# A change to a kernel

A Trainium2 kernel in raw Bass. Each change is traced through the code before it is run; then its result is given, and at the end why.

## The inputs

From the reference program:

~~~python
kernel_name = 'mk_decoder_postln_d1_seqx_r8_eb2bc0'
~~~

The reference program's inputs, by name, type and shape:

~~~text
x: float32 [2, 256, 512]
ctx_4096: float32 [2, 512, 512]
L0_attn_w_attn: float32 [512, 1536]
L0_attn_b_attn: float32 [1536]
L0_attn_w_proj: float32 [512, 512]
L0_attn_b_proj: float32 [512]
L0_xattn_Wq: float32 [512, 4096]
L0_xattn_Wk: float32 [512, 1024]
L0_xattn_Wv: float32 [512, 1024]
L0_xattn_Wo: float32 [4096, 512]
L0_xattn_q_norm_w: float32 [128]
L0_xattn_k_norm_w: float32 [128]
L0_ffn_up: float32 [16, 32, 128]
L0_ffn_down: float32 [16, 128, 32]
L0_ffn_perm: int32 [512]
~~~

## The kernel

This version passes the check below. Parts that the changes do not touch are left out, as marked.

~~~python
from contextlib import ExitStack
import concourse.bass as bass
from concourse import mybir
P = 128
ALU = mybir.AluOpType
ACT = mybir.ActivationFunctionType
AX = mybir.AxisListType
F32 = mybir.dt.float32
F32R = mybir.dt.float32r
I32 = mybir.dt.int32
B, S, D = 2, 256, 512
TOK = B * S
TT = TOK // P
KT = D // P
C = 512
CT = C // P
# ... lines 17 to 21 left out
XH, KVH, HD = 32, 8, 128
GRP = XH // KVH
KEYS = C + S
KTL = KEYS // P
HALF = KEYS // 2
X_SCALE = float(HD) ** -0.5
RMS_EPS = 1e-6
FH, FD, FM = 16, 32, 128
HPT = P // FD
def three_passes(nc, out, a_hi, a_lo, b_hi, b_lo, first, last):
    nc.tensor.matmul(out, a_hi, b_hi, start=first, stop=False)
    nc.tensor.matmul(out, a_hi, b_lo, start=False, stop=False)
    return nc.tensor.matmul(out, a_lo, b_hi, start=False, stop=last)
def f32(ap):
    return ap.bitcast(F32)
class Tensors:
    def __init__(self, nc, ctx):
        self.nc, self.ctx = nc, ctx
    def sb(self, name, shape, dt=F32):
        return self.ctx.enter_context(self.nc.sbuf_tensor(name, shape, dt))
    def sem(self, name):
        return self.ctx.enter_context(self.nc.semaphore(name))
HB = SA_HEADS * B
PER_TILE = P // SA_DIM
LT = S // P
# ... lines 47 to 52 stand in the diff
    order = [("S", 0), ("W", 5), ("V", 0), ("E", (0, 0)), ("V", 1), ("E", (0, 1)), ("V", 2), ("E", (0, 2)), ("CT", 0), ("CX", 0), ("V", 3),
             ("E", (0, 3)), ("R", (0, 0)), ("W", 6), ("R", (0, 1))]
    q = 0
    def parts(count):
        nonlocal q
        for _ in range(count):
            n, r = divmod(q, PARTS)
            if r in (1, 3) and n >= 1:
                order.append(("KT", (n - 1, r // 2)))
            if r == 5 and n + 1 < B * CT:
                order.append(("CT", n + 1))
            order.append(("part", (n, r)))
            if r in (1, 3) and n >= 1:
                order.append(("KX", (n - 1, r // 2)))
            if r == 5 and n + 1 < B * CT:
                order.append(("CX", n + 1))
            q += 1
# ... lines 70 to 105 left out
    order += [("Y", 2), ("Y", 3), ("LN", 2)]
    parts(1)
    order += [("X1", 2), ("LN", 3)]
    parts(1)
# ... lines 110 to 119 stand in the diff
    with ExitStack() as ctx:
        t = Tensors(nc, ctx)
        xT_hi, xT_lo = k.x1_hi, k.x1_lo
# ... lines 123 to 131 stand in the diff
        cols = t.sb("cols", [P, NCOLS])
        nw = t.sb("nw", [P, 1])
        even = t.sb("even", [P, 1])
        odd = t.sb("odd", [P, 1])
# ... lines 136 to 144 stand in the diff
        rinv = t.sb("rinv_self", [P, 2, QUAD, 2])
        stats = t.sb("stats1", [P, TT, 6])
# ... lines 147 to 154 stand in the diff
        k_ms = t.sb("k_ms", [P, KVH])
# ... lines 156 to 163 stand in the diff
        w_in = [t.sem(f"w_in{i}") for i in range(KT)]
# ... lines 165 to 168 left out
        qk_ps, q_out, k_out = t.sem("qk_ps"), t.sem("q_out"), t.sem("k_out")
# ... lines 170 to 173 left out
        p_made, rinv_made, norm_made = t.sem("p_made_self"), t.sem("rinv_made_self"), t.sem("norm_made_self")
# ... lines 175 to 181 left out
        ct_ps, ct_hi, ct_lo = t.sem("ct_ps"), t.sem("ct_hi"), t.sem("ct_lo")
# ... lines 183 to 189 stand in the diff
        block = ctx.enter_context(nc.Block())
        ORDER = order_of_work()
        GH = KVH // 2
        RING, GROUPS = (4, 7), (5, 6)
# ... lines 194 to 201 stand in the diff
                continue
            place[what, a] = at, before[at]
            before[at] = what, a
        def bank_of(what, a):
            if what == "part":
                a = (a[0], a[1] - a[1] % 2)
# ... lines 208 to 213 stand in the diff
        def split_of(p, i):
            if p < 7:
                return w_hi[:, SLOT[p], i, :], w_lo[:, SLOT[p], i, :]
            return k.wq_hi[:, i, :], k.wq_lo[:, i, :]
        @block.sync
        def _(sp):
# ... lines 220 to 247 left out
            for n in range(ROWS):
# ... lines 249 to 254 left out
                if n == B * CT + LT:
                    sp.wait_ge(k_store, 16 * n)
# ... lines 257 to 263 stand in the diff
        @block.gpsimd
        def _(pool):
            nc.gpsimd.memset(ident[:], 0.0).then_inc(const, 1)
            nc.gpsimd.iota(rel, [[1, S]], base=-P, channel_multiplier=-1,
# ... lines 268 to 303 left out
            for what, a in ORDER:
# ... lines 305 to 312 left out
                elif what == "part":
                    n, r = a
                    if r in (3, 5) and n < ROWS:
                        g = r // 2 - 1
# ... lines 317 to 322 stand in the diff
                        .then_inc(rstd_made, 1)
        @block.scalar
        def _(act):
            def weights_hi(p, i):
                act.wait_ge(w_in[i], 16 * (p + 1))
                nc.scalar.activation(split_of(p, i)[0], w_raw[:, i, :], ACT.Copy).then_inc(w_his, 1)
# ... lines 329 to 332 left out
            def exponentials(c, i):
                act.wait_ge(s_half, QUAD * c + i + 1)
                act.wait_ge(s_out, QUAD * c + i + 1)
                for qt, (a, e) in enumerate(((0, P), (P, 3 * P))):
                    nc.scalar.activation(s_sb[:, c % 2, i, a:e], s_sb[:, c % 2, i, a:e], ACT.Exp,
                                         bias=nm[:, c % 2, i, qt:qt + 1], scale=-1.0,
                                         accum_out=rsum[:, c % 2, i, qt:qt + 1]).then_inc(p_made, 1)
            def attention_hi(n):
                b, m, _ = QUADS[2 * n]
                act.wait_ge(o_ps, n + 1)
                nc.scalar.activation(xT_hi[:, m, b * S:(b + 1) * S], bank[:, bank_of("PV", n), 0:S], ACT.Identity,
                                     bias=cols[:, 2 * KT + m:2 * KT + m + 1]).then_inc(at_hi, 1)
            def keys_transposed(n, g):
                act.wait_ge(kt_ps, 2 * n + g + 1)
                if n >= 1:
                    act.wait_ge(k_store, 16 * n)
# ... lines 349 to 354 stand in the diff
                    act.wait_ge(g_ps, 4 * n + g + 1)
                    if n >= 1:
                        act.wait_ge(kt_ps, 2 * n + g - 1)
                    nc.scalar.activation(k_rows[:, w, :].rearrange("p h e -> p (h e)"),
                                         bank[:, bank_of("part", (n, 2 * g)), :], ACT.Copy).then_inc(kg_out, 1)
# ... lines 360 to 388 left out
            for what, a in ORDER:
# ... lines 390 to 413 left out
                elif what == "part":
                    part(*a)
                elif what == "XT":
                    act.wait_ge(x1t_ps, a + 1)
# ... lines 418 to 426 stand in the diff
            nc.vector.memset(minus_half[:], -0.5).then_inc(mask, 1)
# ... lines 428 to 431 left out
            nc.vector.tensor_scalar(odd[:], even[:], -1.0, -SA_SCALE, ALU.mult, ALU.add).then_inc(mask, 1)
# ... lines 433 to 438 left out
                nc.vector.tensor_tensor(cT_lo[:, n % 2, :, :], bank[:, bank_of("CT", n), :].rearrange("p (k t) -> p k t", k=KT),
                                        f32(cT_hi[:, n % 2, :, :]), ALU.subtract).then_inc(ct_lo, 1)
# ... lines 441 to 453 left out
            def take_transposed(c, i):
                if c == 0 and i == 0:
                    dve.wait_ge(xb_made, TT)
                dve.wait_ge(pt_ps, QUAD * c + i + 1)
                nc.vector.tensor_copy(pT[:, c % 2, i, :], bank[:, bank_of("T", (c, i)), 0:3 * P]).then_inc(pt_out, 1)
            def attention_lo(n):
                b, m, _ = QUADS[2 * n]
                w = slice(b * S, (b + 1) * S)
                dve.wait_ge(at_hi, n + 1)
# ... lines 463 to 477 stand in the diff
                    g = r // 2 - 1
                    dve.wait_ge(ksq_made, 2 * n + g + 1)
                    nc.vector.tensor_reduce(k_ss[:, GH * g:GH * (g + 1)], k_sq[:], AX.X, ALU.add).then_inc(kss_made, 1)
                    w = slice(GH * g, GH * (g + 1))
# ... lines 482 to 494 stand in the diff
                                        f32(xT_hi[:, :, tokens(j)]), ALU.subtract).then_inc(xt_lo, 1)
# ... lines 496 to 511 left out
            for what, a in ORDER:
# ... lines 513 to 527 left out
                elif what == "LN":
# ... lines 529 to 536 left out
                    nc.vector.tensor_scalar(var[:, a:a + 1], mv[:, a, 1:2], LN_EPS, None, ALU.add).then_inc(var_made, 1)
                elif what == "XT":
                    dve.wait_ge(x1t_hi, a + 1)
                    nc.vector.tensor_tensor(xT_lo[:, :, tokens(a)],
                                            bank[:, bank_of("XT", a), :].rearrange("p (k t) -> p k t", k=KT),
                                            f32(xT_hi[:, :, tokens(a)]), ALU.subtract).then_inc(x1t_lo, 1)
                elif what == "X1":
# ... lines 544 to 550 stand in the diff
                        nc.vector.tensor_tensor_reduce(out=k.q_sq[:, a, w], in0=bank[:, a, w], in1=k.q[:, a, w],
                                                       scale=1.0, scalar=0.0, op0=ALU.mult, op1=ALU.add,
                                                       accum_out=k.q_ss[:, a * GRP + g:a * GRP + g + 1])\
                            .then_inc(ss_part, 1)
        @block.tensor
        def _(pe):
            def drained(what, a):
                held, i = place[what, a][1]
                if held == "V":
                    pe.wait_ge(v_out, 2 * (i + 1))
                elif held == "T":
                    pe.wait_ge(pt_out, QUAD * i[0] + i[1] + 1)
                elif held == "PV":
                    pe.wait_ge(at_lo, i + 1)
                elif held == "CT":
                    pe.wait_ge(ct_lo, i + 1)
                elif held == "KT":
# ... lines 568 to 579 stand in the diff
                for i in range(KT):
                    last = nc.tensor.transpose(bank[:, j, tokens(i)], x[:, j, i * P:(i + 1) * P], ident[:])
# ... lines 582 to 606 left out
            def scores(c):
                b, m, odds = QUADS[c]
                keys = kT_odd if odds else kT_even
                if c >= 1:
                    pe.wait_ge(s_out, QUAD * c)
                if c < NQ // 2:
                    pe.wait_ge(k_out, m + 1)
                    pe.wait_ge(k_odd_out, m + 1)
                for qt in range(LT):
                    for i in range(QUAD):
                        r = slice(32 * i, 32 * (i + 1))
                        last = nc.tensor.matmul(bank[:, i, qt * P:(2 * qt + 1) * P],
                                                qT[r, m, b * S + qt * P:b * S + (qt + 1) * P],
                                                keys[r, m, b * S:b * S + (qt + 1) * P], start=True, stop=True)
                        if qt == LT - 1:
                            last.then_inc(s_ps, 1)
# ... lines 623 to 626 left out
                    last = nc.tensor.transpose(bank[:, bank_of("T", (c, i)), tokens(j)], s_sb[:, c % 2, i, tokens(j)], ident[:])
# ... lines 628 to 645 left out
                    last = nc.tensor.transpose(bank[:, bank_of("CT", n), tokens(i)], c_raw[:, tokens(i)], ident[:])
# ... lines 647 to 651 left out
                    last = nc.tensor.transpose(bank[:, bank_of("KT", (n, g)), tokens(h)], k_rows[:, GH * g + h, :], ident[:])
# ... lines 653 to 677 left out
            for what, a in ORDER:
# ... lines 679 to 700 left out
                elif what == "XT":
                    pe.wait_ge(x1_made, a + 1)
                    drained("XT", a)
                    for i in range(KT):
                        last = nc.tensor.transpose(bank[:, bank_of("XT", a), tokens(i)], x[:, a, i * P:(i + 1) * P], ident[:])
                    last.then_inc(x1t_ps, 1)
                elif what == "Q":
                    pe.wait_ge(x1t_lo, a + 1)
# ... lines 709 to 720 stand in the diff
FILLERS = ((("W", 2), ("QT", 2), ("QT", 3), ("W", 3)),
           (("Q", 0), None, None, ("Q", 1)),
           (("Q", 2), ("QT", 0), ("QT", 1), ("W", 0)),
# ... lines 724 to 728 left out
class Turn:
    BEFORE = 2
    EACH = UNITS * KTL + 2 * TT + TT
    def __init__(self, i, first=False, more=True, ahead=True):
        self.i, self.first, self.more, self.ahead = i, first, more, ahead
        begin, shift = (self.BEFORE, 0) if first else (self.BEFORE - 2 + self.EACH * i, self.BEFORE - 2)
        shift = self.BEFORE if first else shift
        self.use, self.bank = {}, {}
# ... lines 737 to 756 left out
        order = [("T", 0), ("S", 0), ("T", 1), f[0], f[1], ("T", 2), ("O", 0), ("S", 1), ("T", 3), ("O", 1),
                 ("S", 2), ("T", 4), ("O", 2), ("S", 3), ("T", 5), ("O", 3), f[2], f[3], ("O", 4), ("O", 5)]
# ... lines 759 to 763 left out
        order = [("T", 0), ("T", 1), ("E", 0), f[0], f[1], ("T", 2), ("T", 3), ("E", 1), ("T", 4), ("E", 2),
                 ("T", 5), ("E", 3), f[2], f[3], ("O", 0)]
        return [e for e in order if e is not None and (e[0] != "E" or self.scored(s))]
    def vector_order(self, s):
        f = self.fillers(s)
        order = [("T", 0), ("M", 0), ("T", 1), ("I", 0), f[0], f[1], ("T", 2), ("M", 1), ("T", 3), ("M", 2), ("I", 1),
# ... lines 770 to 772 left out
        return [e for e in order if e is not None and (e[0] not in "MI" or self.scored(s))]
assert Turn.EACH % RING == 0
def cross_attention(nc, d, k):
# ... lines 776 to 784 stand in the diff
        wo_raw = t.sb("wo_raw", [P, GRP, D])
# ... lines 786 to 820 stand in the diff
                                                       t.sem("x2_made"))
# ... lines 822 to 833 left out
        def first_bank(use):
            return 4 + use % RING
# ... lines 836 to 842 left out
        def columns(b):
            return slice(2 * b * GRP, 2 * (b + 1) * GRP)
        @block.sync
        def _(sp):
            wq_view = d["Wq"].rearrange("(k p) (h n) -> h p k n", p=P, n=D)
            wo_view = d["Wo"].rearrange("(h g p) n -> h p g n", p=HD, g=GRP)
            def load_keys(b, i):
                sp.dma_start(k_raw[b][:], k.kT_dram[i, :, b * KEYS:(b + 1) * KEYS]).then_inc(k_in[b], 16)
            def load_values(b, i):
                sp.dma_start(v_raw[:, b, :], k.v_dram[i, :, b * KEYS:(b + 1) * KEYS]).then_inc(v_in[b], 16)
            def load_wq(i):
# ... lines 854 to 863 stand in the diff
            sp.wait_ge(k_split, 2)
            load_keys(0, 1)
            sp.wait_ge(v_split, 2)
            load_values(0, 1)
            sp.wait_ge(k_split, 4)
            load_keys(1, 1)
            sp.wait_ge(wq_split, PIECE)
# ... lines 871 to 896 left out
        def _(pool):
# ... lines 898 to 922 left out
            def inverse_rms(b, i):
                pool.wait_ge(ms_made, 2 * i + b - 1)
                nc.gpsimd.tensor_tensor(q_inv[:, columns(b)], q_ms[:, columns(b)], minus_half[:, columns(b)], ALU.pow)\
                    .then_inc(inv_made, 1)
            def norm(n, s):
# ... lines 928 to 940 stand in the diff
            nc.gpsimd.tensor_tensor(q_inv[:, columns(1)], q_ms[:, columns(1)], minus_half[:, columns(1)], ALU.pow)\
                .then_inc(first_inv, 1)
            pool.wait_ge(first_q_ps, 2)
# ... lines 944 to 1006 left out
        def _(act):
# ... lines 1008 to 1010 left out
            def split_queries(tt, use, at):
                act.wait_ge(ring_full, use + 1)
                nc.scalar.activation(qT_hi[:, :, tt * P:(tt + 1) * P], bank[:, at, :].rearrange("p (g t) -> p g t", g=GRP),
                                     ACT.Copy).then_inc(qt_his, 1)
            def exponentials(n, u, j, at):
                s = UT * (u % 2) + j
                act.wait_ge(nm_made, n + 1)
# ... lines 1018 to 1031 stand in the diff
            def body(turn):
                i = turn.i
# ... lines 1034 to 1052 left out
        def _(dve):
# ... lines 1054 to 1072 left out
            def split_queries(tt, i, at):
                dve.wait_ge(qt_his, TT * i + tt + 1)
                w = slice(tt * P, (tt + 1) * P)
                nc.vector.tensor_tensor(qT_lo[:, :, w], bank[:, at, :].rearrange("p (g t) -> p g t", g=GRP),
                                        f32(qT_hi[:, :, w]), ALU.subtract).then_inc(ring_out, 1)
            def shift(n, u, j, at):
                s = UT * (u % 2) + j
                dve.wait_ge(s_full, n + 1)
                nc.vector.reduce_max(mx[:, s:s + 1], bank[:, at:at + 2, 0:HALF], AX.XY)\
                    .then_inc(mx_made, 1)
                dve.wait_ge(mx_made, n + 1)
                nc.vector.tensor_scalar(nm[:, s:s + 1], mx[:, s:s + 1], q_rms[:, column(u, j)], -1.0,
                                        ALU.mult, ALU.mult).then_inc(nm_made, 1)
            def invert_sum(n, u, j):
                s = UT * (u % 2) + j
                dve.wait_ge(exp_made, n + 1)
                nc.vector.reciprocal(rinv[:, s:s + 1], rsum[:, s:s + 1]).then_inc(rinv_made, 1)
# ... lines 1090 to 1104 stand in the diff
                nc.vector.bn_aggr(k.mv[:, 0, i, :], k.stats[:, i, :]).then_inc(x_mv, 1)
                dve.wait_ge(x_mv, i + 1)
                nc.vector.tensor_scalar(k.var[:, i:i + 1], k.mv[:, 0, i, 1:2], LN_EPS, None, ALU.add).then_inc(var_made, 1)
            def normalise(i):
# ... lines 1109 to 1122 stand in the diff
                    w = slice(g * HD, (g + 1) * HD)
                    nc.vector.tensor_tensor_reduce(out=q_sq[:, 2 + r, w], in0=bank[:, FIRST_Q[r], w], in1=q[:, 2 + r, w],
                                                   scale=1.0, scalar=0.0, op0=ALU.mult, op1=ALU.add,
                                                   accum_out=q_ss[:, (2 + r) * GRP + g:(2 + r) * GRP + g + 1])\
                        .then_inc(first_ss, 1)
            dve.wait_ge(first_ss, 2 * GRP)
# ... lines 1129 to 1176 left out
        def _(pe):
# ... lines 1178 to 1186 left out
            def transposed_queries(tt, i, use, at, first=False):
                if not first:
                    pe.wait_ge(q_out, TT * i + tt + 1 - TT)
                elif tt >= 2:
                    pe.wait_ge(first_q_out, tt - 1)
                if not (first and use < RING):
                    ring_free(use)
# ... lines 1194 to 1204 stand in the diff
                        last = nc.tensor.matmul(bank[:, at + c, 0:HALF], a_hi[:, g, w],
                                                k_part[:, b, c * HALF:(c + 1) * HALF], start=start, stop=stop)
                last.then_inc(s_full, 1)
            def output(tt, i, use, at):
                pe.wait_ge(o_out, UNITS * i + 2 * (tt // 2) + 2)
                w = slice(tt * P, (tt + 1) * P)
                ring_free(use)
                for g in range(GRP):
# ... lines 1213 to 1231 stand in the diff
                    u, b = (s + 1) % UNITS, s // 2
                    for what, a in turn.tensor_order(s):
                        use, at = turn.use.get((s, what, a)), turn.bank.get((s, what, a))
                        if what == "S":
                            if turn.first and s == 0 and a < 2:
                                pe.wait_ge(first_ss, GRP * (a + 1))
# ... lines 1238 to 1282 left out
def feed_forward(nc, d, k):
    with ExitStack() as ctx:
# ... lines 1285 to 1289 left out
        xT_hi = t.sb("x2T_hi", [P, KT, TOK], F32R)
        xT_lo = t.sb("x2T_lo", [P, KT, TOK], F32R)
# ... lines 1292 to 1298 left out
        shift = t.sb("ln_shift", [P, TT])
        yT_hi = t.sb("yT_hi", [P, KT, TOK], F32R)
        yT_lo = t.sb("yT_lo", [P, KT, TOK], F32R)
        x, bank, ident, gather, scatter = k.x, k.bank, k.ident, k.gather, k.scatter
# ... lines 1303 to 1316 left out
        def tokens(j):
            return slice(j * P, (j + 1) * P)
# ... lines 1319 to 1413 left out
        def _(pe):
# ... lines 1415 to 1487 left out
            scatter_group(2, range(TT))
# ... lines 1489 to 1494 stand in the diff
        k = Kept()
        k.x = t.sb("x_rows", [P, TT, D])
        k.x1_hi = t.sb("x1_hi", [P, KT, TOK], F32R)
        k.x1_lo = t.sb("x1_lo", [P, KT, TOK], F32R)
        k.wq_raw = t.sb("wq_raw", [P, KT, D])
        k.wq_hi = t.sb("wq_hi", [P, KT, D], F32R)
        k.wq_lo = t.sb("wq_lo", [P, KT, D], F32R)
        k.q = t.sb("q_rows", [P, TT, D])
        k.q_sq = t.sb("q_sq", [P, TT, D])
        k.k_raw0 = t.sb("xk_raw0", [P, KEYS])
        k.k_in = [t.sem("xk_in0"), t.sem("xk_in1")]
        k.k_store, k.v_store = t.sem("k_store"), t.sem("v_store")
        k.q_ss = t.sb("q_ss", [P, TT * GRP])
        k.q_ms = t.sb("q_ms", [P, TT * GRP])
        k.q_inv = t.sb("q_inv", [P, TT * GRP])
        k.q_rms = t.sb("q_rms", [P, TT * GRP])
        k.minus_half = t.sb("minus_half", [P, TT * GRP])
# ... lines 1512 to 1514 left out
        k.rstd = t.sb("rstd", [P, 2 * TT])
        k.gather = k.wq_hi
        k.scatter = k.wq_lo
        k.ident = t.sb("ident", [P, P])
# ... lines 1519 to 1526 stand in the diff
        "Wv": "L0_xattn_Wv", "Wo": "L0_xattn_Wo", "q_norm": "L0_xattn_q_norm_w", "k_norm": "L0_xattn_k_norm_w",
# ... lines 1528 to 1541 left out
~~~

## The check

Each version is built for the chip and then run in the instruction-level simulator with its race detector on. The run must end, and the outputs must be finite and agree with the reference within bounds. A version can fail by a data race, a semaphore race, a deadlock, NaN or inf, wrong values, a read of memory that it has not written, or a refusal by the build. The simulator fills memory that was never written with NaN and refuses most reads of bytes that still belong to an earlier tile.

## Change 1, to the kernel above

~~~diff
--- before.py
+++ after.py
@@ -47,6 +47,7 @@
 ROWS = B * (CT + LT)
 PARTS = 8
 QUAD = 4
+UT = 4
 QUADS = [(b, m, odd) for b in range(B) for m in range(KT) for odd in range(2)]
 NQ = len(QUADS)
 def order_of_work():
@@ -110,10 +111,30 @@
     order += [("XT", 2), ("X1", 3)]
     parts(max(0, (B * CT + 2) * PARTS - q))
     order += [("XT", 3), ("W", 8)]
-    parts(ROWS * PARTS - q)
+    parts(2)
     order.append(("Q", 0))
-    parts(5)
-    order.append(("Q", 1))
+    parts(2)
+    order += [("Q", 1), ("QM", 0)]
+    for i in range(2):
+        parts(1)
+        order.append(("QT", i))
+    parts(2)
+    order.append(("QM", 1))
+    parts(2)
+    order.append(("KS", 0))
+    for j in range(UT):
+        order.append(("XS", j))
+        parts(1)
+        order.append(("XM", j))
+        if j > 0:
+            order.append(("XI", j - 1))
+        order.append(("XE", j))
+    parts(1)
+    order.append(("XI", UT - 1))
+    parts(max(0, ROWS * PARTS - q))
+    parts(4)
+    order.append(("Q", 2))
+    parts(1)
     assert q == ROWS * PARTS + 5
     return order
 def self_attention_and_keys(nc, d, k):
@@ -123,9 +144,9 @@
         w_raw = k.wq_raw
         w_hi = t.sb("w_hi", [P, 4, KT, D], F32R)
         w_lo = t.sb("w_lo", [P, 4, KT, D], F32R)
+        qT, kT_even, kT_odd, bias, s_sb, pT, cT_hi, cT_lo = k.of_first_stage
         SLOT = (0, 1, 2, 3, 0, 1, 2)
         ON_VECTOR, ON_POOL = (0, 1, 2, 4, 6, 8), (3, 5, 7)
-        kT_odd = t.sb("kT_odd", [P, KT, TOK])
         padded = [v[:].rearrange("p t (g e) -> p t g e", e=2 * SA_DIM) for v in (k.q_sq, k.q)]
         NCOLS = 3 * KT + 2
         col_rows = t.sb("col_rows", [NCOLS, P])
@@ -136,9 +157,6 @@
         even_bias = t.sb("even_bias", [P, KT])
         minus_half = k.minus_half
         c_raw, rel = k.k_raw0[:, 0:D], k.k_raw0[:, D:D + S]
-        bias = t.sb("alibi", [P, QUAD, S])
-        s_sb = t.sb("s_self", [P, 2, QUAD, 3 * P])
-        pT = t.sb("pT_self", [P, 2, QUAD, 3 * P])
         proj_bias = pT[:, 0, 0:2, :].rearrange("p i t -> p (i t)")[:, 0:D]
         nm = t.sb("nm_self", [P, 2, QUAD, 2])
         rsum = t.sb("rsum_self", [P, 2, QUAD, 2])
@@ -147,8 +165,6 @@
         mv = t.sb("mv1", [P, TT, 2])
         var = t.sb("var1", [P, TT])
         rstd = t.sb("rstd1", [P, TT])
-        cT_hi = t.sb("cT_hi", [P, 2, KT, P], F32R)
-        cT_lo = t.sb("cT_lo", [P, 2, KT, P], F32R)
         k_rows = t.sb("k_rows", [P, KVH, HD])
         k_sq = t.sb("k_sq", [P, KVH // 2, HD])
         k_ss = t.sb("k_ss", [P, KVH])
@@ -156,8 +172,6 @@
         k_inv = t.sb("k_inv", [P, KVH])
         kT_st = t.sb("kT_st", [P, KVH, P])
         v_st = t.sb("v_st", [P, KVH, HD])
-        qT = t.sb("qT", [P, KT, TOK])
-        kT_even = t.sb("kT_even", [P, KT, TOK])
         x, bank, ident = k.x, k.bank, k.ident
         bias_in, proj_bias_in = t.sem("bias_in"), t.sem("proj_bias_in")
         x_in = [t.sem(f"x_in{j}") for j in range(TT)]
@@ -183,7 +197,7 @@
         g_ps = t.sem("group_ps")
         kg_out, ksq_made, kss_made, kms_made = t.sem("kg_out"), t.sem("ksq_made"), t.sem("kss_made"), t.sem("kms_made")
         kinv_made, knrm_made = t.sem("kinv_made"), t.sem("knrm_made")
-        vg_out = t.sem("vg_out")
+        vg_out, vg_late = t.sem("vg_out"), t.sem("vg_late")
         kt_ps, kt_out = t.sem("kt_ps"), t.sem("kt_out")
         q_ps, q_rows_out, ss_part = t.sem("q_ps_cross"), t.sem("q_rows_out"), t.sem("ss_part1")
         k_store, v_store = k.k_store, k.v_store
@@ -194,8 +208,8 @@
         before = {4: ("V", 0), 7: ("V", 3), 5: ("V", 1), 6: ("V", 2)}
         place = {}
         for what, a in ORDER:
-            if what in ("T", "PV", "CT", "KT", "XT"):
-                at = RING[sum(1 for e in place if e[0] in ("T", "PV", "CT", "KT", "XT")) % 2]
+            if what in ("T", "PV", "CT", "KT", "XT", "QT"):
+                at = RING[sum(1 for e in place if e[0] in ("T", "PV", "CT", "KT", "XT", "QT")) % 2]
             elif what == "Y" or what == "part" and a[1] % 2 == 0 and a[0] < ROWS:
                 at = GROUPS[sum(1 for e in place if e[0] in ("Y", "part")) % 2]
             else:
@@ -208,6 +222,11 @@
             return place[what, a][0]
         def tokens(j):
             return slice(j * P, (j + 1) * P)
+        def half_keys(p):
+            return slice(p * HALF, (p + 1) * HALF)
+        def first_tile(j):
+            g, tt = j // 2, j % 2
+            return g, tt, slice(tt * GRP + g, tt * GRP + g + 1)
         def rows_of(n):
             b, j = (n % B, n // B) if n < B * CT else ((n - B * CT) // LT, CT + (n - B * CT) % LT)
             return b * KTL + j
@@ -257,7 +276,10 @@
                     sp.wait_ge(bias_made, QUAD * NQ)
                     sp.wait_ge(ct_ps, B * CT)
                     sp.dma_start(k.k_raw0[:], k.kT_dram[0, :, 0:KEYS]).then_inc(k.k_in[0], 16)
-                sp.wait_ge(vg_out, 2 * n + 2)
+                    sp.wait_ge(v_store, 16 * n)
+                    sp.dma_start(k.v_raw[:, 0, :], k.v_dram[0, :, 0:KEYS]).then_inc(k.v_in[0], 16)
+                sp.wait_ge(vg_out, n + 1)
+                sp.wait_ge(vg_late, n + 1)
                 sp.dma_start(v_view[:, :, rows_of(n), :], v_st[:]).then_inc(v_store, 16)
                 sp.wait_ge(kt_out, 2 * n + 2)
                 sp.dma_start(k_view[:, :, rows_of(n), :], kT_st[:]).then_inc(k_store, 16)
@@ -317,6 +339,17 @@
                         w = slice(GH * g, GH * (g + 1))
                         pool.wait_ge(kms_made, 2 * n + g + 1)
                         nc.gpsimd.tensor_tensor(k_inv[:, w], k_ms[:, w], minus_half[:, w], ALU.pow).then_inc(kinv_made, 1)
+                        pool.wait_ge(kinv_made, 2 * n + g + 1)
+                        nc.gpsimd.tensor_tensor(k_rows[:, w, :], k_rows[:, w, :], k_inv[:, w].rearrange("p (h a) -> p h a", a=1)
+                                                .to_broadcast([P, GH, HD]), ALU.mult).then_inc(knrm_made, 1)
+                elif what == "QM" and a == 0:
+                    pool.wait_ge(k.first_ms, 1)
+                    nc.gpsimd.tensor_tensor(k.q_inv[:, 0:2 * GRP], k.q_ms[:, 0:2 * GRP], minus_half[:, 0:2 * GRP], ALU.pow)\
+                        .then_inc(k.first_inv, 1)
+                elif what == "XI":
+                    pool.wait_ge(k.rinv_made, a + 1)
+                    nc.gpsimd.tensor_scalar(k.prob[:, a, :], k.prob[:, a, :], k.rinv[:, a:a + 1], 1.0, ALU.mult, ALU.mult)\
+                        .then_inc(k.prob_made, 1)
                 elif what == "LN":
                     pool.wait_ge(var_made, a + 1)
                     nc.gpsimd.tensor_tensor(rstd[:, a:a + 1], var[:, a:a + 1], minus_half[:, 0:1], ALU.pow)\
@@ -349,6 +382,12 @@
                 nc.scalar.activation(kT_st[:, GH * g:GH * (g + 1), :].rearrange("p h e -> p (h e)"),
                                      bank[:, bank_of("KT", (n, g)), :], ACT.Copy, scale=nw[:]).then_inc(kt_out, 1)
             def part(n, r):
+                if r == 0 and n >= 1:
+                    act.wait_ge(g_ps, 4 * n)
+                    if n >= 2:
+                        act.wait_ge(v_store, 16 * (n - 1))
+                    nc.scalar.activation(v_st[:, GH:KVH, :].rearrange("p h e -> p (h e)"),
+                                         bank[:, bank_of("part", (n - 1, 6)), :], ACT.Copy).then_inc(vg_late, 1)
                 if r in (2, 4) and n < ROWS:
                     g = r // 2 - 1
                     w = slice(GH * g, GH * (g + 1))
@@ -418,9 +457,25 @@
                     nc.scalar.activation(xT_hi[:, :, tokens(a)],
                                          bank[:, bank_of("XT", a), :].rearrange("p (k t) -> p k t", k=KT), ACT.Copy)\
                         .then_inc(x1t_hi, 1)
-                elif what == "Q":
+                elif what == "Q" and a < 2:
                     act.wait_ge(q_ps, a + 1)
                     nc.scalar.activation(k.q[:, a, :], bank[:, a, :], ACT.Copy).then_inc(q_rows_out, 1)
+                elif what == "QT":
+                    act.wait_ge(k.ring_full, a + 1)
+                    nc.scalar.activation(k.qT_hi[:, :, tokens(a)],
+                                         bank[:, bank_of("QT", a), :].rearrange("p (g t) -> p g t", g=GRP), ACT.Copy)\
+                        .then_inc(k.qt_his, 1)
+                elif what == "KS":
+                    act.wait_ge(k.k_in[0], 16)
+                    for p in range(2):
+                        nc.scalar.activation(k.k_hi[:, 0, half_keys(p)], k.k_raw0[:, half_keys(p)], ACT.Copy)\
+                            .then_inc(k.first_hi, 1)
+                elif what == "XE":
+                    act.wait_ge(k.nm_made, a + 1)
+                    at = 2 * (a % 2)
+                    nc.scalar.activation(k.prob[:, a, :].rearrange("p (a e) -> p a e", a=2), bank[:, at:at + 2, 0:HALF],
+                                         ACT.Exp, bias=k.nm[:, a:a + 1], scale=k.q_rms[:, first_tile(a)[2]],
+                                         accum_out=k.rsum[:, a:a + 1]).then_inc(k.exp_made, 1)
         @block.vector
         def _(dve):
             nc.vector.memset(even[:], 0.0).then_inc(mask, 1)
@@ -463,15 +518,13 @@
                 nc.vector.scalar_tensor_tensor(out=xT_lo[:, m, w], in0=bank[:, bank_of("PV", n), 0:S],
                                                scalar=cols[:, 2 * KT + m:2 * KT + m + 1], in1=f32(xT_hi[:, m, w]),
                                                op0=ALU.add, op1=ALU.subtract).then_inc(at_lo, 1)
-            def take_values(n, g):
-                dve.wait_ge(g_ps, 4 * n + g + 3)
+            def take_values(n):
+                dve.wait_ge(g_ps, 4 * n + 3)
                 if n >= 1:
                     dve.wait_ge(v_store, 16 * n)
-                nc.vector.tensor_copy(v_st[:, GH * g:GH * (g + 1), :].rearrange("p h e -> p (h e)"),
-                                      bank[:, bank_of("part", (n, 4 + 2 * g)), :]).then_inc(vg_out, 1)
+                nc.vector.tensor_copy(v_st[:, 0:GH, :].rearrange("p h e -> p (h e)"),
+                                      bank[:, bank_of("part", (n, 4)), :]).then_inc(vg_out, 1)
             def part(n, r):
-                if r == 0 and n >= 1:
-                    take_values(n - 1, 1)
                 if n == ROWS:
                     return
                 if r in (3, 5):
@@ -482,13 +535,7 @@
                     dve.wait_ge(kss_made, 2 * n + g + 1)
                     nc.vector.tensor_scalar(k_ms[:, w], k_ss[:, w], 1.0 / HD, RMS_EPS, ALU.mult, ALU.add).then_inc(kms_made, 1)
                 if r == 6:
-                    take_values(n, 0)
-                if r in (5, 7):
-                    g = r // 2 - 2
-                    w = slice(GH * g, GH * (g + 1))
-                    dve.wait_ge(kinv_made, 2 * n + g + 1)
-                    nc.vector.tensor_tensor(k_rows[:, w, :], k_rows[:, w, :], k_inv[:, w].rearrange("p (h a) -> p h a", a=1)
-                                            .to_broadcast([P, GH, HD]), ALU.mult).then_inc(knrm_made, 1)
+                    take_values(n)
             for j in range(TT):
                 dve.wait_ge(xt_hi, j + 1)
                 nc.vector.tensor_tensor(xT_lo[:, :, tokens(j)], bank[:, j, :].rearrange("p (k t) -> p k t", k=KT),
@@ -544,7 +591,36 @@
                     dve.wait_ge(rstd_made, a + 1)
                     nc.vector.tensor_scalar(x[:, a, :], x[:, a, :], mv[:, a, 0:1], rstd[:, a:a + 1],
                                             ALU.subtract, ALU.mult).then_inc(x1_made, 1)
-                elif what == "Q":
+                elif what == "QT":
+                    dve.wait_ge(k.qt_his, a + 1)
+                    nc.vector.tensor_tensor(k.qT_lo[:, :, tokens(a)],
+                                            bank[:, bank_of("QT", a), :].rearrange("p (g t) -> p g t", g=GRP),
+                                            f32(k.qT_hi[:, :, tokens(a)]), ALU.subtract).then_inc(k.ring_out, 1)
+                elif what == "QM" and a == 0:
+                    dve.wait_ge(ss_part, 2 * GRP)
+                    nc.vector.tensor_scalar(k.q_ms[:, 0:2 * GRP], k.q_ss[:, 0:2 * GRP], 1.0 / HD, RMS_EPS, ALU.mult, ALU.add)\
+                        .then_inc(k.first_ms, 1)
+                elif what == "QM":
+                    dve.wait_ge(k.first_inv, 1)
+                    nc.vector.tensor_scalar(k.q_rms[:, 0:2 * GRP], k.q_inv[:, 0:2 * GRP], X_SCALE, None, ALU.mult)\
+                        .then_inc(k.first_rms, 1)
+                    dve.wait_ge(k.first_rms, 1)
+                elif what == "KS":
+                    for p in range(2):
+                        dve.wait_ge(k.first_hi, p + 1)
+                        nc.vector.tensor_tensor(k.k_lo[:, 0, half_keys(p)], k.k_raw0[:, half_keys(p)],
+                                                f32(k.k_hi[:, 0, half_keys(p)]), ALU.subtract).then_inc(k.k_split, 1)
+                elif what == "XM":
+                    at = 2 * (a % 2)
+                    dve.wait_ge(k.s_full, a + 1)
+                    nc.vector.reduce_max(k.mx[:, a:a + 1], bank[:, at:at + 2, 0:HALF], AX.XY).then_inc(k.mx_made, 1)
+                    dve.wait_ge(k.mx_made, a + 1)
+                    nc.vector.tensor_scalar(k.nm[:, a:a + 1], k.mx[:, a:a + 1], k.q_rms[:, first_tile(a)[2]], -1.0,
+                                            ALU.mult, ALU.mult).then_inc(k.nm_made, 1)
+                elif what == "XI":
+                    dve.wait_ge(k.exp_made, a + 1)
+                    nc.vector.reciprocal(k.rinv[:, a:a + 1], k.rsum[:, a:a + 1]).then_inc(k.rinv_made, 1)
+                elif what == "Q" and a < 2:
                     dve.wait_ge(q_rows_out, a + 1)
                     for g in range(GRP):
                         w = slice(g * HD, (g + 1) * HD)
@@ -568,12 +644,16 @@
                     pe.wait_ge(kt_out, 2 * i[0] + i[1] + 1)
                 elif held == "XT":
                     pe.wait_ge(x1t_lo, i + 1)
+                elif held == "QT":
+                    pe.wait_ge(k.ring_out, i + 1)
                 elif held == "Y":
                     pe.wait_ge(y_sum, i + 1)
                 elif i[1] < 4:
                     pe.wait_ge(kg_out, 2 * i[0] + i[1] // 2 + 1)
+                elif i[1] == 4:
+                    pe.wait_ge(vg_out, i[0] + 1)
                 else:
-                    pe.wait_ge(vg_out, 2 * i[0] + i[1] // 2 - 1)
+                    pe.wait_ge(vg_late, i[0] + 1)
             pe.wait_ge(const, 4)
             for j in range(TT):
                 pe.wait_ge(x_in[j], 16)
@@ -709,12 +789,34 @@
                     if a == 0:
                         pe.wait_ge(s_out, QUAD * NQ)
                         pe.wait_ge(w_los, 6 * KT)
+                    if a == 2:
+                        pe.wait_ge(k.exp_made, 3)
+                    at = a % 2
                     for i in range(KT):
-                        last = three_passes(nc, bank[:, a, :], xT_hi[:, i, tokens(a)], xT_lo[:, i, tokens(a)],
+                        last = three_passes(nc, bank[:, at, :], xT_hi[:, i, tokens(a)], xT_lo[:, i, tokens(a)],
                                             k.wq_hi[:, i, :], k.wq_lo[:, i, :], i == 0, i == KT - 1)
-                    last.then_inc(q_ps, 1)
+                    last.then_inc(q_ps if a < 2 else k.first_q_ps, 1)
+                elif what == "QT":
+                    pe.wait_ge(q_rows_out, a + 1)
+                    drained("QT", a)
+                    for g in range(GRP):
+                        last = nc.tensor.transpose(bank[:, bank_of("QT", a), tokens(g)], k.q[:, a, g * HD:(g + 1) * HD], ident[:])
+                    last.then_inc(k.ring_full, 1)
+                elif what == "XS":
+                    g, tt, _ = first_tile(a)
+                    if a == 0:
+                        pe.wait_ge(k.ring_out, 2)
+                        pe.wait_ge(k.k_split, 2)
+                        pe.wait_ge(ss_part, 2 * GRP)
+                    elif a >= 2:
+                        pe.wait_ge(k.exp_made, a - 1)
+                    for a_hi, k_part, start, stop in ((k.qT_hi, k.k_hi, True, False), (k.qT_hi, k.k_lo, False, False),
+                                                      (k.qT_lo, k.k_hi, False, True)):
+                        for p in range(2):
+                            last = nc.tensor.matmul(bank[:, 2 * (a % 2) + p, 0:HALF], a_hi[:, g, tokens(tt)],
+                                                    k_part[:, 0, half_keys(p)], start=start, stop=stop)
+                    last.then_inc(k.s_full, 1)
 UNITS = 2 * B
-UT = 4
 TILES = UNITS * UT
 PIECE = 4
 RING = 3
@@ -776,9 +878,6 @@
     with ExitStack() as ctx:
         t = Tensors(nc, ctx)
         k_raw = (k.k_raw0, t.sb("xk_raw1", [P, KEYS]))
-        v_raw = t.sb("xv_raw", [P, B, KEYS])
-        k_hi = t.sb("xk_hi", [P, B, KEYS], F32R)
-        k_lo = t.sb("xk_lo", [P, B, KEYS], F32R)
         v_hi = t.sb("xv_hi", [P, B, KEYS], F32R)
         v_lo = t.sb("xv_lo", [P, B, KEYS], F32R)
         wq_raw, wq_hi, wq_lo = k.wq_raw, k.wq_hi, k.wq_lo
@@ -786,35 +885,28 @@
         wo_hi = t.sb("wo_hi", [P, GRP, D], F32R)
         wo_lo = t.sb("wo_lo", [P, GRP, D], F32R)
         q, q_sq, q_ss, q_ms, q_inv, q_rms, minus_half = k.q, k.q_sq, k.q_ss, k.q_ms, k.q_inv, k.q_rms, k.minus_half
-        qT_hi = t.sb("qT_hi", [P, GRP, TOK], F32R)
-        qT_lo = t.sb("qT_lo", [P, GRP, TOK], F32R)
-        prob = t.sb("prob", [P, 2 * UT, KEYS])
-        mx = t.sb("x_mx", [P, 2 * UT])
-        nm = t.sb("x_nm", [P, 2 * UT])
-        rsum = t.sb("x_rsum", [P, 2 * UT])
-        rinv = t.sb("x_rinv", [P, 2 * UT])
         pT_hi = t.sb("pT_hi", [P, KTL, UT * P], F32R)
         pT_lo = t.sb("pT_lo", [P, KTL, UT * P], F32R)
         oT_hi = t.sb("oT_hi", [P, GRP, TOK], F32R)
         oT_lo = t.sb("oT_lo", [P, GRP, TOK], F32R)
         x, bank, ident = k.x, k.bank, k.ident
-        k_in = k.k_in
-        v_in = [t.sem("xv_in0"), t.sem("xv_in1")]
+        qT_hi, qT_lo, k_hi, k_lo, v_raw = k.qT_hi, k.qT_lo, k.k_hi, k.k_lo, k.v_raw
+        prob, mx, nm, rsum, rinv = k.prob, k.mx, k.nm, k.rsum, k.rinv
+        k_in, v_in = k.k_in, k.v_in
         wq_in, wo_in = t.sem("wq_in"), t.sem("wo_in")
         piece_hi = t.sem("piece_hi")
-        k_split, v_split, wq_split, wo_split = t.sem("xk_split"), t.sem("xv_split"), t.sem("wq_split"), t.sem("wo_split")
-        ring_full = t.sem("ring_full")
-        ring_out = t.sem("ring_out")
-        q_out, qt_his = t.sem("xq_out"), t.sem("qt_his")
+        k_split, ring_full, ring_out = k.k_split, k.ring_full, k.ring_out
+        v_split, wq_split, wo_split = t.sem("xv_split"), t.sem("wq_split"), t.sem("wo_split")
+        q_out, qt_his = t.sem("xq_out"), k.qt_his
         ss_part, ms_made = t.sem("ss_part"), t.sem("ms_made")
-        first_ss, first_ms = t.sem("first_ss"), t.sem("first_ms")
-        first_hi, first_inv, first_rms = t.sem("first_keys_hi"), t.sem("first_inv"), t.sem("first_rms")
-        first_q_ps, first_q_out = t.sem("first_q_ps"), t.sem("first_q_out")
+        first_ss, first_ms = t.sem("first_ss"), k.first_ms
+        first_inv, first_rms = k.first_inv, k.first_rms
+        first_q_ps, first_q_out = k.first_q_ps, t.sem("first_q_out")
         FIRST_Q = (0, 3)
         flag, begun = t.sb("flag", [P, 1]), t.sem("begun")
         inv_made, rms_made = t.sem("inv_made"), t.sem("rms_made")
-        s_full, mx_made, nm_made = t.sem("s_full"), t.sem("x_mx_made"), t.sem("x_nm_made")
-        exp_made, rinv_made, prob_made = t.sem("exp_made"), t.sem("x_rinv_made"), t.sem("prob_made")
+        s_full, mx_made, nm_made = k.s_full, k.mx_made, k.nm_made
+        exp_made, rinv_made, prob_made = k.exp_made, k.rinv_made, k.prob_made
         pt_his = t.sem("pt_his")
         o_full, o_his, o_out = t.sem("o_full"), t.sem("o_his"), t.sem("o_out")
         x_stats, x_mv, var_made, rstd_made, x2_made = (t.sem("x_stats"), t.sem("x_mv"), t.sem("x_var"), t.sem("x_rstd"),
@@ -854,10 +946,9 @@
                 sp.dma_start(wq_raw[:], wq_view[i, :, :, :]).then_inc(wq_in, 16)
             def load_wo(i):
                 sp.dma_start(wo_raw[:], wo_view[i, :, :, :]).then_inc(wo_in, 16)
-            sp.wait_ge(k.v_store, 16 * ROWS)
-            load_values(0, 0)
             sp.wait_ge(k.k_store, 16 * ROWS)
             load_keys(1, 0)
+            sp.wait_ge(k.v_store, 16 * ROWS)
             load_values(1, 0)
             load_wq(1)
             load_wo(0)
@@ -928,13 +1019,8 @@
                 wait_alone(rinv_made, n + 1)
                 nc.gpsimd.tensor_scalar(prob[:, s, :], prob[:, s, :], rinv[:, s:s + 1], 1.0, ALU.mult, ALU.mult)\
                     .then_inc(prob_made, 1)
-            pool.wait_ge(first_ms, 1)
-            nc.gpsimd.tensor_tensor(q_inv[:, columns(0)], q_ms[:, columns(0)], minus_half[:, columns(0)], ALU.pow)\
-                .then_inc(first_inv, 1)
             for p in range(2):
                 values(0, p, 0, p)
-            for j in range(UT):
-                norm(j, j)
             for p in range(2):
                 keys(1, p, 0, 2 + p)
             pool.wait_ge(first_ms, 2)
@@ -1018,14 +1104,6 @@
                 nc.scalar.activation(prob[:, s, :].rearrange("p (a e) -> p a e", a=2),
                                      bank[:, at:at + 2, 0:HALF], ACT.Exp, bias=nm[:, s:s + 1],
                                      scale=q_rms[:, column(u, j)], accum_out=rsum[:, s:s + 1]).then_inc(exp_made, 1)
-            for tt in range(2):
-                split_queries(tt, tt, first_bank(tt))
-            act.wait_ge(k_in[0], 16)
-            for p in range(2):
-                w = slice(p * HALF, (p + 1) * HALF)
-                nc.scalar.activation(k_hi[:, 0, w], k_raw[0][:, w], ACT.Copy).then_inc(first_hi, 1)
-            for j in range(UT):
-                exponentials(j, 0, j, 2 * j)
             for r in range(2):
                 act.wait_ge(first_q_ps, r + 1)
                 nc.scalar.activation(q[:, 2 + r, :], bank[:, FIRST_Q[r], :], ACT.Copy).then_inc(first_q_out, 1)
@@ -1090,15 +1168,6 @@
             def add_output(tt, use, at):
                 dve.wait_ge(ring_full, use + 1)
                 nc.vector.tensor_tensor(x[:, tt, :], bank[:, at, :], x[:, tt, :], ALU.add).then_inc(ring_out, 1)
-            nc.vector.tensor_scalar(q_ms[:, columns(0)], q_ss[:, columns(0)], 1.0 / HD, RMS_EPS, ALU.mult, ALU.add)\
-                .then_inc(first_ms, 1)
-            for tt in range(2):
-                split_queries(tt, 0, first_bank(tt))
-            for p in range(2):
-                w = slice(p * HALF, (p + 1) * HALF)
-                dve.wait_ge(first_hi, p + 1)
-                nc.vector.tensor_tensor(k_lo[:, 0, w], k_raw[0][:, w], f32(k_hi[:, 0, w]), ALU.subtract)\
-                    .then_inc(k_split, 1)
             def statistics(i):
                 nc.vector.bn_stats(k.stats[:, i, :], x[:, i, :]).then_inc(x_stats, 1)
                 dve.wait_ge(x_stats, i + 1)
@@ -1109,14 +1178,6 @@
                 dve.wait_ge(rstd_made, i + 1)
                 nc.vector.tensor_scalar(x[:, i, :], x[:, i, :], k.mv[:, 0, i, 0:1], k.rstd[:, i:i + 1],
                                         ALU.subtract, ALU.mult).then_inc(x2_made, 1)
-            dve.wait_ge(first_inv, 1)
-            nc.vector.tensor_scalar(q_rms[:, columns(0)], q_inv[:, columns(0)], X_SCALE, None, ALU.mult).then_inc(first_rms, 1)
-            dve.wait_ge(first_rms, 1)
-            for j in range(UT + 1):
-                if j < UT:
-                    shift(j, 0, j, 2 * j)
-                if j > 0:
-                    invert_sum(j - 1, 0, j - 1)
             for r in range(2):
                 dve.wait_ge(first_q_out, r + 1)
                 for g in range(GRP):
@@ -1194,11 +1255,10 @@
                 for g in range(GRP):
                     last = nc.tensor.transpose(bank[:, at, g * P:(g + 1) * P], q[:, tt, g * HD:(g + 1) * HD], ident[:])
                 last.then_inc(ring_full, 1)
-            def scores(n, u, j, at, early=False):
+            def scores(n, u, j, at):
                 g, tt = tile_of(u, j)
                 b, w = u // 2, slice(tt * P, (tt + 1) * P)
-                if not early:
-                    pe.wait_ge(exp_made, n - 1)
+                pe.wait_ge(exp_made, n - 1)
                 for a_hi, k_part, start, stop in ((qT_hi, k_hi, True, False), (qT_hi, k_lo, False, False),
                                                   (qT_lo, k_hi, False, True)):
                     for c in range(2):
@@ -1213,19 +1273,12 @@
                     last = three_passes(nc, bank[:, at, :], oT_hi[:, g, w], oT_lo[:, g, w],
                                         wo_hi[:, g, :], wo_lo[:, g, :], g == 0, g == GRP - 1)
                 last.then_inc(ring_full, 1)
-            for tt in range(2):
-                transposed_queries(tt, 0, tt, first_bank(tt), first=True)
-            pe.wait_ge(ring_out, Turn.BEFORE)
-            pe.wait_ge(k_split, 2)
-            for j in range(UT):
-                scores(j, 0, j, 2 * j, early=True)
-            for r in range(2):
-                pe.wait_ge(exp_made, r + 1)
-                w = slice((2 + r) * P, (3 + r) * P)
-                for m in range(KT):
-                    last = three_passes(nc, bank[:, FIRST_Q[r], :], k.x1_hi[:, m, w], k.x1_lo[:, m, w],
-                                        wq_hi[:, m, :], wq_lo[:, m, :], m == 0, m == KT - 1)
-                last.then_inc(first_q_ps, 1)
+            pe.wait_ge(exp_made, UT)
+            w = slice(3 * P, 4 * P)
+            for m in range(KT):
+                last = three_passes(nc, bank[:, FIRST_Q[1], :], k.x1_hi[:, m, w], k.x1_lo[:, m, w],
+                                    wq_hi[:, m, :], wq_lo[:, m, :], m == 0, m == KT - 1)
+            last.then_inc(first_q_ps, 1)
             def body(turn):
                 i = turn.i
                 for s in range(UNITS):
@@ -1489,6 +1542,32 @@
             scatter_group(3, range(TT))
 class Kept:
     pass
+def handed_on(nc, k, ctx):
+    t = Tensors(nc, ctx)
+    with ExitStack() as early:
+        first = Tensors(nc, early)
+        k.of_first_stage = (first.sb("qT", [P, KT, TOK]), first.sb("kT_even", [P, KT, TOK]),
+                            first.sb("kT_odd", [P, KT, TOK]), first.sb("alibi", [P, QUAD, S]),
+                            first.sb("s_self", [P, 2, QUAD, 3 * P]), first.sb("pT_self", [P, 2, QUAD, 3 * P]),
+                            first.sb("cT_hi", [P, 2, KT, P], F32R), first.sb("cT_lo", [P, 2, KT, P], F32R))
+    k.qT_hi = t.sb("qT_hi", [P, GRP, TOK], F32R)
+    k.qT_lo = t.sb("qT_lo", [P, GRP, TOK], F32R)
+    k.k_hi = t.sb("xk_hi", [P, B, KEYS], F32R)
+    k.k_lo = t.sb("xk_lo", [P, B, KEYS], F32R)
+    k.prob = t.sb("prob", [P, 2 * UT, KEYS])
+    k.v_raw = t.sb("xv_raw", [P, B, KEYS])
+    k.mx = t.sb("x_mx", [P, 2 * UT])
+    k.nm = t.sb("x_nm", [P, 2 * UT])
+    k.rsum = t.sb("x_rsum", [P, 2 * UT])
+    k.rinv = t.sb("x_rinv", [P, 2 * UT])
+    t.sb("rest_of_first_stage", [P, 4 * KT * P - B * KEYS - 8 * UT])
+    k.v_in = [t.sem("xv_in0"), t.sem("xv_in1")]
+    k.ring_full, k.ring_out, k.qt_his = t.sem("ring_full"), t.sem("ring_out"), t.sem("qt_his")
+    k.k_split, k.first_hi = t.sem("xk_split"), t.sem("first_keys_hi")
+    k.first_ms, k.first_inv, k.first_rms = t.sem("first_ms"), t.sem("first_inv"), t.sem("first_rms")
+    k.first_q_ps = t.sem("first_q_ps")
+    k.s_full, k.mx_made, k.nm_made = t.sem("s_full"), t.sem("x_mx_made"), t.sem("x_nm_made")
+    k.exp_made, k.rinv_made, k.prob_made = t.sem("exp_made"), t.sem("x_rinv_made"), t.sem("prob_made")
 def build(nc, d):
     with ExitStack() as ctx:
         t = Tensors(nc, ctx)
@@ -1519,8 +1598,10 @@
         k.bank = ctx.enter_context(nc.psum_tensor("bank", [P, 8, 512], F32))
         k.kT_dram = nc.dram_tensor("kT_by_head", [KVH, HD, B * KEYS], F32, kind="Internal").ap()
         k.v_dram = nc.dram_tensor("v_by_head", [KVH, P, B * KEYS], F32, kind="Internal").ap()
-        self_attention_and_keys(nc, d, k)
-        cross_attention(nc, d, k)
+        with ExitStack() as both:
+            handed_on(nc, k, both)
+            self_attention_and_keys(nc, d, k)
+            cross_attention(nc, d, k)
         feed_forward(nc, d, k)
 _INS = {"x": "x", "ctx": "ctx_4096", "w_attn": "L0_attn_w_attn", "b_attn": "L0_attn_b_attn",
         "w_proj": "L0_attn_w_proj", "b_proj": "L0_attn_b_proj", "Wq": "L0_xattn_Wq", "Wk": "L0_xattn_Wk",
~~~

### Trace

1. The diff in order.
- `UT = 4` moves up. `order_of_work` gets a new tail with QM, QT, KS, XS, XM, XI, XE and Q 2.
- Eight first-stage tensors now come from `k.of_first_stage`.
- `vg_late` is added. "QT" joins the RING banks (4, 7). `half_keys` and `first_tile` are added.
- SP loads `v_raw[:, 0, :]` at n = 10 and waits on both halves of `v_st`.
- Pool takes over the key normalisation, QM 0 and XI.
- ACT takes the second value half, QT, KS and XE. DVE loses them and gains QT, QM, KS, XM and XI.
- PE: `drained` is extended, Q 2 goes to bank 0, QT to the ring, XS to banks 0-3.
- `cross_attention` drops the moved prologue and borrows buffers and semaphores.
- `handed_on` overlays two sets of tensors. `build` wraps both stages in it.

2. Counts in the order. If `q` is 80 after XT 3: 82, Q 0, 84, Q 1, QM 0, 85, QT 0, 86, QT 1, 88, QM 1, 90, KS. XS 0..3 precede parts (11,2)..(11,5), giving 94. Part (11,6) gives 95, then XI 3. `parts(max(0, ROWS * PARTS - q))` gives 96, and 4 + 1 more give 101. The assert `q == ROWS * PARTS + 5` holds.

3. The overlay in bytes per partition.
- Early set: qT 0, kT_even 8192, kT_odd 16384, alibi 24576, s_self 28672, pT_self 40960, cT_hi 53248, cT_lo 57344, end 61440.
- Later set: qT_hi 0, qT_lo 8192, k_hi 16384, k_lo 22528, prob 28672, v_raw 53248, mx/nm/rsum/rinv 59392..59520, then 480 words (1920 bytes), end 61440.
The sets coincide, so nothing outside is overlapped.

4. Is there space? The first stage holds the same total as before. The second grows by 1920.
- Kept: 68608 in large tensors, 320 in small q tensors, 32 rstd, 512 ident, and about 176 assumed for the unseen lines, so near 69648. Handed on: 61440.
- Cross: 3072 + 12288 + 24576 + 24576 + 16384 + 4 = 80900. Total near 211988, under about 208 KiB.
- The first stage's own part is 65536 + 14336 (k_rows, k_sq, kT_st, v_st) + 512 + about 530 of small tensors, about 80914, on the same base. That stage already fits, at about the same peak. Unseen tensors leave a little doubt.

5. Are old bytes still in use when new ones are written?
- ACT QT writes `qT_hi` over qT after `k.ring_full`. PE reached that transpose behind every self score, and the Trainium skill says matmuls start and complete in program order. DVE's `qT_lo` over kT_even follows `qt_his`.
- KS writes k_hi over kT_odd after ACT's QT waits, so PE's reads are over.
- `k_lo[:, 0]` covers 22528..25600, touching alibi. The bias is consumed before `s_out` reaches QUAD * NQ, which PE awaited at Q 0.
- XE writes prob slots 0..3, bytes 28672..40960, exactly s_self. Its last readers are PE transposes before Q 0. `proj_bias` in pT starts at 40960 and is not touched in this stage.

6. Does the SP load of `v_raw` at 53248..56320 hit live cT_hi? At n = 10 SP waits `v_store` 160, so row 9's values were stored after its groups, and PE had passed context row 7. DVE's read of cT_hi for CT 7 precedes `ct_lo`, which that row needed. The DRAM source for batch 0 is rows 0, 2, 4, 6, 8, 9, all landed by 160. `mx` and its neighbours lie in cT_lo slot 1, last used by row 7. XM comes after `s_full`, later on PE.

7. Value halves. DVE: `take_values(n)` waits g_ps 4n+3 and v_store 16n. ACT at part (n,0) waits g_ps 4n, all of row n-1, and v_store 16(n-1), so row n-2 has left `v_st`.
- n = 1: g_ps 4, no store needed. n = 6: g_ps 24, store 80. n = 12: g_ps 48, store 176. ACT's r == 0 branch has no ROWS guard, so row 11 is taken.
- SP row n waits `vg_out` n+1 and `vg_late` n+1, both supplied.
- `drained` for i[1] == 4 waits vg_out, for 6 waits vg_late. Could a Y hold a bank of (n,6) before part (n+1,0)? The old DVE copy stood at the same place in the order and DVE also took Y, and that version passes. ACT sits no later.

8. Key normalisation on Pool. It waits `kinv_made` on its own pow, then scales `k_rows`, incrementing `knrm_made`. DVE reads only k_sq and k_ss there. ACT rewrites k_rows after `kt_ps` 2n+g-1, which follows PE's transpose of the same group one row back. The operands are SBUF only, legal on GpSimd, and each Q7 core keeps its own partitions.

9. RING with QT: KT(9,0), KT(9,1), QT 0, QT 1, KT(10,0), KT(10,1). QT 0 waits kt_out 19, supplied by KX (9,0) before it. KT(10,0) waits `ring_out` 1, from DVE's QT 0. Both ACT and DVE finished the bank, since DVE waits `qt_his`.

10. Banks 0-3. Q 0 and Q 1 are read by ACT, then by DVE after `q_rows_out`. XS 0 waits ss_part 8, so both are free. XS 1 uses banks 2, 3, free since s_out. XS 2 waits exp_made 1, XS 3 waits 2. Q 2 writes bank 0 after exp_made 3, when XE 2 has read banks 0, 1; XM 2 read them earlier. In the next stage bank 3 waits exp_made 4. Each XS bank holds one accumulation group.

11. Can the new items deadlock? KS needs k_in, which needs k_store 160 and KX (9,1) after part (10,3), well before q = 90. SP issues that load before its row-10 vg waits. XS 2 needs XE 0, which needs XM 0; between them ACT part (11,2) needs g_ps 45 and kt_ps 21, both issued. XS 3 needs XE 1. DVE part (11,3) needs ACT's squares and groups already supplied; Pool's pow there needs only kms from that same DVE part. XI 0 follows XE 0. QM 1 on DVE needs Pool's pow at QM 0, fed by first_ms. No cycle.

12. First reads. q_ms follows ss_part 8. q_rms is awaited by DVE through `first_rms`, and ACT's XE reads it after `nm_made`, later on DVE. `rsum` is read after exp_made, `rinv` by Pool after rinv_made, k_lo by PE after k_split 2, k_hi before it through first_hi.

13. Removed prologue. The carried totals are ring_full 2, ring_out 2, qt_his 2, k_split 2, s_full/mx/nm/exp/rinv/prob 4 each, first_ms/inv/rms 1 each, first_q_ps 1. All but `first_q_ps` equal the old prologue's totals, and the new stage itself adds the second `first_q_ps`, so `first_ms` 2, `first_q_ps` 2 and the turns' waits still match. `v_in[0]` has its 16. `load_values(1, 0)` still follows `v_store` 16 * ROWS.

14. `first_tile` gives g = j // 2, tt = j % 2, column tt * GRP + g, which fits the q_ss layout `a * GRP + g`. Whether it equals `tile_of(0, j)` is in left-out lines. A mismatch would give wrong values; nothing printed indicates one.

15. Forecast: no fault emerges. The riskiest new access is the DMA into `v_raw[:, 0, :]` over cT_hi, closed by `sp.wait_ge(v_store, 16 * n)`. Next is XE into prob over s_self, closed by PE order before `s_full`. Remaining doubt lies in the tight SBUF total and the unseen `tile_of`.

Verdict before the run: it passes the check (chance of passing: 80 in 100).

### Result

The version failed with a data race.

~~~text
RaceCondition: Single-core race (core 0)
WRITE(flag) without proper synchronization with prior op READ(v_st) that updates v_store to 192, but this WRITE only waited on v_store >= 176. The prior op is SDMA packets on HWDGE queue of SP (qSPDynamicHW) engines 0,1,2,3,4,5,6,7,8,9,10,11,12,13,14,15 (#76 on engine 0).
Prior Instruction I-206 :  SP DMACopy wait:S[vg_late]>=12 out=[dt.float32@v_by_head_set+1408:[[1536, 128], [196608, 8], [1, 128]]] in=[dt.float32@v_st_set:[[1024, 128], [128, 8], [1, 128]]] queue=qSPDynamicHW mode=Copy oob_is_err=True cce_op=AluOpType.bypass single_packet=False ant_dge_precooked=True  update:S[v_store]+=16
Current Instruction I-5261 : DVE Memset out=[dt.float32@flag_set:[[1, 128], [1, 1]]] mode=Const constant=0  update:S[begun]++1
~~~

## Trying a fix

The message says that the DVE memset of `flag` overwrites bytes of `v_st` that the last value store may still read. DVE has waited for `v_store` 176; that store brings it to 192. `take_values(11)` waits for 16 * 11 and nothing printed on DVE waits for more. The change moved qT and kT_even from behind `v_st` into `handed_on`. Without padding `v_st` now spans 76808..80904 of the first stage's own part, while the second stage puts `oT_lo` at 72704..80896 and `flag` at 80896. Moving `flag` alone would leave `oT_lo`, likely written by DVE, over `kT_st` and `v_st`: the early load into `v_raw[:, 0, :]` no longer orders batch 0 after `v_store` 192. DVE must therefore wait for both last stores before the second stage.

~~~diff
--- before.py
+++ after.py
@@ -629,4 +629,6 @@
                                                        accum_out=k.q_ss[:, a * GRP + g:a * GRP + g + 1])\
                             .then_inc(ss_part, 1)
+            dve.wait_ge(v_store, 16 * ROWS)
+            dve.wait_ge(k_store, 16 * ROWS)
         @block.tensor
         def _(pe):
~~~

Both waits stand behind all first-stage DVE work, so the memset of `flag` follows `v_store` 192. Row 11's stores need `vg_out` 12, `vg_late` 12 and `kt_out` 24; DVE's share is done by then, ACT, PE and Pool supply the rest without a later DVE step, so no deadlock is expected. No space or count changes. The remaining risk is another overlay, hidden by this race, between the stages or in `feed_forward`, where the allocation also moved. Chance of passing: 72 in 100.

The patched version passed the check.

The run confirms that the patched version passes the simulator's check, not run on a chip. It does not show that `oT_lo` raced or that the `k_store` wait was needed; "DVE must" is too strong, as separate bytes for `flag` would end the reported overlap. The waits cure the fault but over-order: all second-stage DVE work follows both stores. The writer of `oT_lo` and the order behind its first write stand in left-out lines. "`v_st` now spans 76808..80904" should read 76820..80916. The allocation of `feed_forward` did not move: its tensors still start behind the kept ones, and only the tensors of the two earlier stages that lay there before have moved.

## Why change 1 failed

The rule is the one on the Trainium skill's DMA page: only the full completion count shows that a DMA is done, its reads of the source included. A chip could be harmed, since a zero could enter `v_by_head`. In the earlier kernel `kT_even` was allocated last and lay under `flag`; its readers were matmuls that had finished by then, so no DMA read those bytes.

The trace in hindsight. Step 3 is where the check stopped short: "The sets coincide, so nothing outside is overlapped." That compares only the handed-on sets. The private tensors of the two stages overlap too, and the change shifted both layouts. Step 4 had the numbers, 80900 for the cross stage and about 80914 for the first, but used them only for capacity. Set side by side, they put `flag` in the last bytes of `v_st`. The printed small tensors sum to 532 + 512, so the estimate was 2 bytes off.

Step 7 checked reuse of `v_st` by its own writers only, and noted DVE's `v_store` wait as 16n without asking what follows row 11, whose store no printed DVE wait covered. Step 15 ranked `v_raw` over `cT_hi` as the riskiest access and missed the word over `v_st`. Step 13's semaphore totals say nothing about addresses.

To carry over. When tensors move between scopes that reuse SBUF, lay out by address every tensor of both stages, the one-word ones too, and for each overlap find what orders the new access after the last old one. Where the old one is a DMA's, reading or writing, a wait for the full count of its last transfer, on the engine itself or on one that it has waited for, gives that order.
